# A change to a kernel

A Trainium2 kernel in raw Bass. Each change is traced through the code before it is run; then its result is given, and at the end why.

## The inputs

The reference program's inputs, by name, type and shape:

~~~text
x: float32 [12500, 128]
src: int32 [200000]
dst: int32 [200000]
edge_attr_128: float32 [200000, 128]
L0_gnn_W_atom: float32 [128, 128]
L0_gnn_b_atom: float32 [128]
L0_gnn_W_bond: float32 [128, 128]
L0_gnn_b_bond: float32 [128]
L0_gnn_eps: float32 [3]
L0_gnn_W1: float32 [3, 128, 256]
L0_gnn_b1: float32 [3, 256]
L0_gnn_g1: float32 [3, 256]
L0_gnn_be1: float32 [3, 256]
L0_gnn_W2: float32 [3, 256, 128]
L0_gnn_b2: float32 [3, 128]
L0_gnn_gn: float32 [3, 128]
L0_gnn_bet: float32 [3, 128]
L0_gnn_W_out: float32 [128, 128]
L0_gnn_b_out: float32 [128]
L1_gnn_W_l: float32 [128, 128]
L1_gnn_b_l: float32 [128]
L1_gnn_W_r: float32 [128, 128]
L2_gnn_W: float32 [128, 128]
L2_gnn_A_left: float32 [4, 32, 1]
L2_gnn_A_right: float32 [4, 32, 1]
L2_gnn_residual_projection: float32 [128, 128]
L3_gnn_W_l: float32 [128, 128]
L3_gnn_W_r: float32 [128, 128]
L3_gnn_att: float32 [128]
L3_gnn_bias: float32 [128]
L3_gnn_ln_w: float32 [128]
L3_gnn_ln_b: float32 [128]
~~~

## The kernel

This version passes the check below. Parts that the changes do not touch are left out, as marked.

~~~python
from contextlib import ExitStack, contextmanager
import concourse.bass as bass
from concourse import mybir
P = 128
N, E, D = 12500, 200000, 128
BLOCKS = -(-N // P)
NP = BLOCKS * P
TILES = -(-E // P)
UNROLL = 16
ROUNDS = -(-(TILES + BLOCKS - 1) // UNROLL)
STEPS = ROUNDS * UNROLL
G = 4
JG = UNROLL // G
GROUP = G * P
GROUPS = -(-E // GROUP)
GSTEPS = GROUPS + BLOCKS - 1
KG = -(-GSTEPS // P)
# ... lines 18 to 20 left out
KT = STEPS // P
# ... lines 22 to 27 left out
W = 132
# ... lines 29 to 32 left out
HEADS = 4
HD = 32
# ... lines 35 to 43 left out
ds = bass.ds
# ... lines 45 to 51 left out
def phase(nc, name, sems, soft=()):
    with ExitStack() as ctx:
        names = sems.split() + ["gate"]
        first = SOFT[-1].sem.num + 1
        handles = [nc.alloc_semaphore(f"{name}_{n}", num=first + i) for i, n in enumerate(names)]
        s = {**dict(zip(names, handles)), **dict(zip(dict(soft), SOFT))}
        def sb(n, shape, dt=F32):
            return ctx.enter_context(nc.sbuf_tensor(f"{name}_{n}", shape, dt))
        def ps(n, shape, dt=F32):
            return ctx.enter_context(nc.psum_tensor(f"{name}_{n}", shape, dt))
        with ExitStack() as inner:
            yield (lambda: inner.enter_context(nc.Block())), s, sb, ps
        nc.all_engine_barrier(sems_to_clear=range(first, first + len(names)))
        for c, total in zip(SOFT, dict(soft).values()):
            c.base += total
        for h in handles:
            nc.release_semaphore(h)
def await_(eng, s, sem, value):
    if isinstance(sem, Soft):
        sem, value = sem.sem, value + sem.base
    eng.wait_ge(sem, value)
    eng.sem_inc(s["gate"], 1)
def wait_soft(eng, soft, value):
    eng.wait_ge(soft.sem, soft.base + value)
def along(ap, n):
    return ap.unsqueeze(2).to_broadcast([ap.shape[0], ap.shape[1], n])
def across(ap, k):
    return ap.unsqueeze(1).to_broadcast([ap.shape[0], k, ap.shape[1]])
# ... lines 80 to 234 left out
            nc.vector.tensor_copy(junk[0:1, 0:1], k.zeros[0:1, 0:1]).then_inc(s["rows"], 1)
            dve.wait_ge(s["rows"], 1)
def step_tables(nc, k, name, from_sort):
    with phase(nc, name, "stored split conv turned out tail kept",
               soft=() if from_sort else {"rows": 32 * KT}) as (block, s, sb, ps):
# ... lines 240 to 244 left out
        turned = ps("turned", [P, 2, 4, P])
# ... lines 246 to 255 left out
        else:
# ... lines 257 to 263 left out
                    pool.indirect_dma_start(raw[:, i % n, 0:P], None, k.src_rows, off).then_inc(s["rows"].sem, 16)
                    pool.indirect_dma_start(raw[:, i % n, P:2 * P], None, k.dst_rows, off).then_inc(s["rows"].sem, 16)
                    wait_soft(pool, s["rows"], 32 * (i + 1))
            @blk.sync
            def _(sp):
                line = k.key_dram[1:1 + STEPS * P].rearrange("(i p e) -> i p e", p=P, e=P)
# ... lines 270 to 311 left out
                nc.tensor.transpose(turned[:, i % n, 1, :], val[:, i % n, P:2 * P], k.ident[:, :]).then_inc(s["turned"], 1)
# ... lines 313 to 319 left out
def group_tables(nc, k):
    with phase(nc, "groups", "iota v src grp tabled row_in done cnt sums split turned out",
               soft={"rows": 16 * KG}) as (block, s, sb, ps):
        line_i, line = sb("line_i", [P, GROUPS], I32), sb("line", [P, GROUPS])
# ... lines 324 to 330 left out
        ctl = sb("ctl", [P, KG, 2], I32)
# ... lines 332 to 334 left out
        sums, turned = ps("sums", [P, 512]), ps("turned", [P, 2, G, P])
# ... lines 336 to 345 left out
                    ap=grp_i[:, i:i + 1], axis=0)).then_inc(s["rows"].sem, 16)
# ... lines 347 to 372 left out
        def _(act):
            loc = k.loc[:, :].rearrange("p (s u) -> p s u", u=G)
# ... lines 375 to 454 left out
        before = sb("before", [P, P])
# ... lines 456 to 556 left out
            pool.sem_inc(s["added"], 1)
# ... lines 558 to 560 left out
                nc.gpsimd.tensor_tensor(place[:, :], place[:, :], pick[:, d, :], ALU.add).then_inc(s["added"], 1)
# ... lines 562 to 575 left out
        for q, soft in enumerate(k.scat):
# ... lines 577 to 587 left out
        for soft in k.scat:
# ... lines 589 to 591 left out
def program(nc, t, out):
    def sb(name, shape, dt=F32):
# ... lines 594 to 599 left out
    k.iota_i, k.iota = sb("iota_i", [P, P], I32), sb("iota", [P, P])
# ... lines 601 to 607 left out
    k.idx, k.loc = sb("idx", [P, TW], I32), sb("loc", [P, KG * P * G])
# ... lines 609 to 613 left out
    k.key_dram = nc.dram_tensor("key_dram", (STEPS * P + 2,), I32).ap()
# ... lines 615 to 625 left out
    k.tables_dram = [(nc.dram_tensor(f"idx_dram{n}", (P, TW), I32).ap(),
# ... lines 627 to 668 left out
def node_input(nc, k, t):
    with phase(nc, "nin", "w x_free var std hn turned copied prod v stored used scat_in",
               soft={"x_in": 16 * NR}) as (block, s, sb, ps):
        x, c, sq, h = (sb(n, [P, NB, P]) for n in ("x", "c", "sq", "h"))
        st = sb("st", [P, 4, NB])
# ... lines 674 to 678 left out
        turned, prod = ps("turned", [P, 2, 512]), ps("prod", [P, 2, 512])
# ... lines 680 to 727 left out
        def _(pe):
# ... lines 729 to 731 left out
            with pe.Fori(0, NR) as i:
# ... lines 733 to 736 left out
                await_(pe, s, s["copied"], i + 1)
# ... lines 738 to 762 left out
def mlp(nc, k, t, layer):
    last = layer == L - 1
    with phase(nc, f"mlp{layer}", "w staged turned copied mm1 ev1 bn bn_var bn_std bn_out act1 mm2 ev2 act2 rows done "
               "stored used x_free var std hn turned2 copied2 prod v bnst st_free scat_in",
               soft={"x_in": 16 * NR} if last else ()) as (block, s, sb, ps):
# ... lines 768 to 780 left out
        turned = ps("turned", [P, 2, 512])
# ... lines 782 to 791 left out
            st = sb("st", [P, 4, NB])
# ... lines 793 to 796 left out
        def _(sp):
            sp.dma_start(w1[:, :], t["L0_gnn_W1"][layer]).then_inc(s["w"], 16)
            sp.dma_start(w2[:, :, :], t["L0_gnn_W2"][layer].rearrange("(h p) n -> p h n", p=P)).then_inc(s["w"], 16)
# ... lines 800 to 804 left out
            for n, v in enumerate((t["L0_gnn_b2"], t["L0_gnn_gn"], t["L0_gnn_bet"])):
                sp.dma_start(cols2[:, n:n + 1], v[layer].rearrange("(p a) -> p a", a=1)).then_inc(s["w"], 16)
# ... lines 807 to 841 left out
        def _(pe):
            pe.wait_ge(s["w"], 16 * NW)
            tv, zv, pv = flat(turned[:, :, :]), z, flat(prod[:, :, :])
            with pe.Fori(0, NR) as i:
# ... lines 846 to 849 left out
                await_(pe, s, s["copied"], i + 1)
# ... lines 851 to 887 left out
        def _(act):
            act.sem_inc(s["ev1"], 2)
            act.sem_inc(s["ev2"], 1)
            act.sem_inc(s["rows"], 1)
            act.sem_inc(s["used"], 1)
            act.wait_ge(s["w"], 16 * NW)
            with act.Fori(0, NR) as i:
                await_(act, s, s["turned"], i + 2)
                nc.scalar.copy(zT[:, :], flat(turned[:, :, :])[:, 0:NB * P]).then_inc(s["copied"], 1)
# ... lines 897 to 916 left out
            with act.Fori(0, NR) as i:
# ... lines 918 to 922 left out
                if last:
                    layer_norm_std(nc, s, act, i, st)
                    await_(act, s, s["turned2"], i + 1)
                    nc.scalar.copy(hT2, flat(turned[:, :, :])[:, 0:NB * P]).then_inc(s["copied2"], 1)
        @blk.vector
        def _(dve):
# ... lines 929 to 937 left out
            dve.sem_inc(s["turned"], 1)
# ... lines 939 to 965 left out
            with dve.Fori(0, NR) as i:
# ... lines 967 to 973 left out
                    dve.sem_inc(s["rows"], 1)
# ... lines 975 to 982 left out
                else:
# ... lines 984 to 986 left out
                    nc.vector.tensor_tensor(tab[:, :, :], p, across(rowv[:, 0, :], NB), ALU.add).then_inc(s["rows"], 1)
# ... lines 988 to 993 left out
def ring_counts(lead):
    return {f"gat{q}": 64 * (ROUNDS + (1 if q < lead else 0)) for q in range(JG)}
def gather_ring(nc, s, pool, k, idxs, rows, table, lead, width):
    gat = [s["gat0"], s["gat1"], s["gat2"], s["gat3"]]
    def gather(g, q):
        await_(pool, s, s["idx_ready"], g + 1)
        for u in range(G):
            pool.indirect_dma_start(rows[:, q, u, 0:width], None, table,
                                    bass.IndirectOffsetOnAxis(ap=idxs[:, q, u:u + 1], axis=0)).then_inc(gat[q].sem, 16)
# ... lines 1003 to 1007 left out
    for q in range(JG):
        wait_soft(pool, gat[q], 64 * (ROUNDS + (1 if q < lead else 0)))
def refill(nc, s, k, act, idxs, m, q):
    nc.scalar.copy(idxs[:, q, :], k.idx[:, ds(m * G, G)]).then_inc(s["idx_ready"], 1)
def slot_counts():
    return {f"gat{q}": 64 * len(range(q, GROUPS, RING)) for q in range(RING)}
def some_registers(eng, name, n):
    return [(eng.alloc_register(f"{name}{j}"), eng.alloc_register(f"{name}{j}_held")) for j in range(n)]
def reload(eng, regs, row, lo, hi):
    n = row.shape[1]
    eng.load([loaded for loaded, _ in regs[0:n]], row)
    for j, (loaded, held) in enumerate(regs[0:n]):
        eng.reg_alu(held, loaded, lo[j % len(lo)], ALU.max)
    return [eng.snap(held, min_val=lo[j % len(lo)], max_val=hi[j % len(hi)]) for j, (_, held) in enumerate(regs[0:n])]
CTL = KG * P
def steps_of(eng, regs, k, st):
    n = min(8, GSTEPS - st)
    both = reload(eng, regs, k.blockrow[0:1, CTL + 2 * st:CTL + 2 * (st + n)], (0, 1), (RING - 1, GROUPS))
    return both[0::2], both[1::2]
def blocks_of(dve, regs, k, st):
# ... lines 1028 to 1037 stand in the diff
    a = k.acc[:, ds(block * W, width)]
    if st >= 1:
        dve.wait_ge(s["accd"], st)
    nc.vector.tensor_tensor(a, a, seg[:, st % 4, 0:width], ALU.add).then_inc(s["accd"], 1)
def group_sums(nc, pe, s, seg, hot, msg, st, width, ready):
    pe.wait_ge(s["hot"], st + 1)
    pe.wait_ge(s[ready], st + 1)
    if st >= 4:
        pe.wait_ge(s["accd"], st - 3)
    for u in range(G):
        ins = nc.tensor.matmul(seg[:, st % 4, 0:width], hot[:, st % 4, u, :], msg[:, st % 4, u, 0:width],
                               start=u == 0, stop=u == G - 1)
# ... lines 1050 to 1060 stand in the diff
        @blk.sync
        def _(sp):
            regs = some_registers(sp, f"end{layer}_", 16)
            def load(g):
                sp.dma_start(ring[:, g % RING].rearrange("p u f -> p (u f)"), k.eprime[g]).then_inc(loaded[g % RING], 16)
            for g in range(RING):
                load(g)
            for g in range(GROUPS):
                wait_soft(sp, gat[g % RING], 64 * (g // RING + 1))
                sp.sem_inc(s["ready"], 1)
                f = g - LAG
                if f >= 0 and f + RING < GROUPS:
                    if f % 16 == 0:
                        ends = ends_of(sp, regs, k, f)
                    await_(sp, s, s["added"], ends[f % 16])
                    load(f + RING)
        @blk.gpsimd
        def _(pool):
            for g in range(GROUPS):
                q = g % RING
                pool.wait_ge(loaded[q], 16 * (g // RING + 1))
                for u in range(G):
                    pool.indirect_dma_start(rows[:, q, u, :], None, k.table, bass.IndirectOffsetOnAxis(
                        ap=k.idx[:, g * G + u:g * G + u + 1], axis=0)).then_inc(gat[q].sem, 16)
            for q in range(RING):
# ... lines 1086 to 1094 stand in the diff
                group_sums(nc, pe, s, seg, hot, msg, st, D, "relu")
        @blk.vector
# ... lines 1097 to 1118 stand in the diff
def accumulate(nc, s, dve, k, seg, g, where, width, at, credits=2, between=None, slots=2):
    await_(dve, s, s["seg"], g + 1 + credits)
    for u in range(G):
        a = k.acc[:, ds(where[u] * W, width)]
        dve.wait_ge(s["accd"], g * G + u + slots * G)
        nc.vector.tensor_tensor(a, a, seg[:, at[u]:at[u] + width], ALU.add).then_inc(s["accd"], 1)
        if between:
            between(u)
# ... lines 1127 to 1136 stand in the diff
        def _(sp):
            regs = some_registers(sp, "end_mean", 16)
            for g in range(GROUPS):
                wait_soft(sp, gat[g % RING], 64 * (g // RING + 1))
                sp.sem_inc(s["ready"], 1)
                f = g - LAG
                if f >= 0 and f + RING < GROUPS:
                    if f % 16 == 0:
                        ends = ends_of(sp, regs, k, f)
                    await_(sp, s, s["copied"], ends[f % 16])
                    sp.sem_inc(s["free"], 1)
        @blk.gpsimd
        def _(pool):
            for g in range(GROUPS):
                q = g % RING
                if g >= RING:
                    pool.wait_ge(s["free"], g - RING + 1)
                for u in range(G):
                    pool.indirect_dma_start(rows[:, q, u, 0:P], None, k.table, bass.IndirectOffsetOnAxis(
                        ap=k.idx[:, g * G + u:g * G + u + 1], axis=0)).then_inc(gat[q].sem, 16)
            for q in range(RING):
                wait_soft(pool, gat[q], 64 * len(range(q, GROUPS, RING)))
        @blk.scalar
        def _(act):
            regs = some_registers(act, "ctl_mean", 16)
            act.wait_ge(s["one"], 1)
            for st in range(GSTEPS):
                if st % 8 == 0:
                    slots, groups = steps_of(act, regs, k, st)
                await_(act, s, s["ready"], groups[st % 8])
                if st >= 4:
                    act.wait_ge(s["seg"], st - 3)
                nc.scalar.copy(msg[:, st % 4, :, 0:P + 1],
                               rows[:, ds(slots[st % 8], 1), :, 0:P + 1].rearrange("p a u f -> p (a u) f")
                               ).then_inc(s["copied"], 1)
        @blk.tensor
        def _(pe):
            for st in range(GSTEPS):
                group_sums(nc, pe, s, seg, hot, msg, st, P + 1, "copied")
        @blk.vector
# ... lines 1177 to 1189 stand in the diff
    with phase(nc, "nmean", "w wa var std hn turned copied prod v stored used done staged deg tab_in "
               "moved row top scat_in x_used", soft={"x_in0": 8 * NR, "x_in1": 8 * NR}) as (block, s, sb, ps):
        c, sq, h = (sb(n, [P, NB, P]) for n in ("c", "sq", "h"))
        xs = sb("x", [P, 2, NB, P])
        st = sb("st", [P, 4, NB])
        hT = sb("hT", [P, NB * P])
        tabg = sb("tabg", [P, NB, W])
        res = sb("res", [P, NB, P])
        wl, wrp = sb("wl", [P, P]), sb("wrp", [P, P])
        wcat = sb("wcat", [P, P + 2 * HEADS])
# ... lines 1200 to 1202 left out
        ht = sb("ht", [P, BLOCKS, HEADS])
        padmask = sb("padmask", [P, 1])
        top = sb("top", [P, HEADS])
        topr = sb("topr", [HEADS, 2])
        diag = sb("diag", [HEADS, HEADS])
        topb = sb("topb", [P, HEADS])
        turned, prod = ps("turned", [P, 2, 512]), ps("prod", [P, 2, 512])
        big = ps("big", [P, 3, 512])
        small = ps("small", [P, 512])
        blk = block()
        PER = 3 + LN_VECTOR + 1
        @blk.sync
        def _(sp):
# ... lines 1216 to 1232 left out
            sp.wait_ge(s["moved"], 1)
            sp.dma_start(k.table_gat[(BLOCKS - 1) * P:NP, D:W], ht[:, BLOCKS - 1, :]).then_inc(s["stored"], 16)
# ... lines 1235 to 1247 left out
        def _(dve):
# ... lines 1249 to 1259 left out
            with dve.Fori(0, NR // 2) as r:
                for d in range(2):
# ... lines 1262 to 1268 left out
                    nc.vector.tensor_tensor(h[:, :, :], acc_rows(k, i), along(rdeg[:, :], P), ALU.mult).then_inc(s["staged"], 1)
# ... lines 1270 to 1279 left out
            dve.sem_inc(s["moved"], 1)
# ... lines 1281 to 1295 left out
        def _(act):
            act.sem_inc(s["used"], 1)
            act.sem_inc(s["x_used"], 2)
            with act.Fori(0, NR) as i:
                await_(act, s, s["turned"], 2 * i + 1)
                nc.scalar.copy(hT[:, :], flat(turned[:, :, :])[:, 0:NB * P]).then_inc(s["copied"], 1)
                layer_norm_std(nc, s, act, i, st)
                await_(act, s, s["turned"], 2 * i + 2)
                nc.scalar.copy(hT[:, :], flat(turned[:, :, :])[:, 0:NB * P]).then_inc(s["copied"], 1)
                await_(act, s, s["prod"], 2 * i + 2)
                await_(act, s, s["used"], i + 1)
                nc.scalar.copy(tabg[:, 0:6, :].rearrange("p (q r) c -> p q r c", r=3),
                               big[:, 0:2, 0:3 * (P + 8)].rearrange("p q (r c) -> p q r c", r=3)[:, :, :, 0:W])
                nc.scalar.copy(tabg[:, 6:7, :], big[:, 2:3, 0:W]).then_inc(s["tab_in"], 1)
                nc.scalar.copy(k.hsn[:, ds(i * NB, NB), :][:, 0:6, 0:HEADS].rearrange("p (q r) h -> p q r h", r=3),
                               big[:, 0:2, 0:3 * (P + 8)].rearrange("p q (r c) -> p q r c", r=3)[:, :, :, W:W + HEADS])
                nc.scalar.copy(k.hsn[:, ds(i * NB + 6, 1), 0:HEADS], big[:, 2:3, W:W + HEADS]).then_inc(s["done"], 1)
                nc.scalar.copy(res[:, :, :], blocks(flat(prod[:, :, :])[:, 0:NB * P])).then_inc(s["done"], 1)
        @blk.tensor
        def _(pe):
# ... lines 1316 to 1318 left out
            with pe.Fori(0, NR) as i:
# ... lines 1320 to 1323 left out
                await_(pe, s, s["copied"], 2 * i + 1)
# ... lines 1325 to 1332 left out
                await_(pe, s, s["copied"], 2 * i + 2)
# ... lines 1334 to 1338 left out
                ins.then_inc(s["prod"], 1)
                await_(pe, s, s["done"], 3 * i + 3)
            pe.wait_ge(s["top"], 1)
            nc.tensor.transpose(small[0:HEADS, 0:P], top[:, :], k.ident[:, :]).then_inc(s["row"], 1)
            pe.wait_ge(s["top"], 2)
# ... lines 1344 to 1357 stand in the diff
        blk = block()
        @blk.gpsimd
        def _(pool):
            gather_ring(nc, s, pool, k, idxs, rows, k.table_gat, 2, W)
        @blk.tensor
        def _(pe):
            def turn(g, j):
                await_(pe, s, s["hot"], g + 1)
                await_(pe, s, s["copied"], g + 1)
                for u in range(G):
                    ins = nc.tensor.transpose(turned[:, j % 2, u * P:(u + 1) * P], hot[:, j % 4, u, :], k.ident[:, :])
                ins.then_inc(s["turned"], 1)
            def left_scores(g, j, where):
                await_(pe, s, s["copied"], g + 3)
                await_(pe, s, s["score"], g + 1)
                for u in range(G):
                    ins = nc.tensor.matmul(left[:, j % 2, u * 8:(u + 1) * 8], hotT[:, j % 2, u, :],
                                           k.hsn[:, ds(where[u], 1), :].rearrange("p b h -> p (b h)"),
                                           start=True, stop=True)
# ... lines 1377 to 1383 stand in the diff
                                           start=True, stop=True)
                ins.then_inc(s["seg"], 1)
            pe.sem_inc(s["seg"], 4)
            where, _ = load_registers(pe, k.blockrow[0:1, 0:3 * G], "pb0", 0, BLOCKS - 1)
            turn(0, 0)
# ... lines 1389 to 1402 left out
        def _(act):
            def copy_turned(g, j):
                d = j % 2
                await_(act, s, s["turned"], g + 1)
                await_(act, s, s["left"], g + 1)
                nc.scalar.copy(hotT[:, d], turned[:, d].rearrange("p (u e) -> p u e", e=P)).then_inc(s["copied"], 1)
            def weights_of(g, j):
# ... lines 1410 to 1418 stand in the diff
            for m in range(JG):
                refill(nc, s, k, act, idxs, m, m)
            for m in range(3):
                copy_turned(m, m)
            for m in range(2):
# ... lines 1424 to 1427 left out
                    g = r * JG + j
                    copy_turned(g + 3, j + 3)
                    weights_of(g + 2, j + 2)
                    next_indices(g + 2, j + 2)
        @blk.vector
# ... lines 1433 to 1439 stand in the diff
                lv = left[:, d, 0:G * 8].rearrange("p (u c) -> p u c", c=8)
                if n == 0:
                    await_(dve, s, s["left"], g + 3)
                    await_(dve, s, gat[j % JG], (r + j // JG) * 64 + 64)
                    nc.vector.tensor_tensor(t0[:, d], rows[:, j % JG, :, P:W], lv[:, :, 0:HEADS], ALU.add
                                            ).then_inc(s["score_step"], 1)
                elif n == 1:
                    await_(dve, s, s["score_step"], 2 * g + 1)
                    nc.vector.scalar_tensor_tensor(sc[:, d], t0[:, d], 0.2, t0[:, d], ALU.mult, ALU.max
                                                   ).then_inc(s["score_step"], 1)
                elif n == 2:
                    await_(dve, s, s["score_step"], 2 * g + 2)
                    nc.vector.tensor_tensor(ex[:, d], sc[:, d], lv[:, :, HEADS:8], ALU.subtract).then_inc(s["sc"], 1)
                else:
                    await_(dve, s, s["score"], g + 2)
# ... lines 1455 to 1466 stand in the diff
            for m in range(2):
                for n in range(4):
                    score_step(0, m, m, n)
                scale(m, m)
            with dve.Fori(0, ROUNDS) as r:
                where, _ = load_registers(dve, k.blockrow[0:1, ds(r * UNROLL, UNROLL)], "b_gat", 0, BLOCKS - 1)
                for j in range(JG):
                    g = r * JG + j
                    one_hot(g + 3, j + 3)
                    score_step(r, g + 2, j + 2, 0)
                    def next_scores(u):
                        if u < 3:
                            score_step(r, g + 2, j + 2, u + 1)
                    accumulate(nc, s, dve, k, seg[:, j % 2], g, where[j * G:(j + 1) * G], W, at, 4, next_scores)
                    scale(g + 2, j + 2)
            dve.wait_ge(s["accd"], STEPS + 2 * G)
            dve.wait_ge(s["score"], ROUNDS * JG + 4)
def node_gat(nc, k, t):
    with phase(nc, "ngat", "w once row top var std hn turned copied prod v stored used done right_read low "
               "expd x_used", soft={"x_in0": 16 * NR, "x_in1": 16 * NR}) as (block, s, sb, ps):
        c, sq, h = (sb(n, [P, NB, P]) for n in ("c", "sq", "h"))
        xs, ress = sb("x", [P, 2, NB, P]), sb("res", [P, 2, NB, P])
        st = sb("st", [P, 4, NB])
        hT = sb("hT", [P, NB * P])
        tab = sb("tab", [P, NB, P])
        wl, wr, att = sb("wl", [P, P]), sb("wr", [P, P]), sb("att", [P, P])
        e1, den = sb("e1", [P, NB, HEADS]), sb("den", [P, NB, HEADS])
# ... lines 1494 to 1496 left out
        turned, prod = ps("turned", [P, 2, 512]), ps("prod", [P, 2, 512])
        right = ps("right", [P, 2, 512])
        small = ps("small", [P, 512])
        blk = block()
        PER = 7 + LN_VECTOR + 4
        @blk.sync
        def _(sp):
            sp.dma_start(wl[:, :], t["L3_gnn_W_l"]).then_inc(s["w"], 16)
            sp.dma_start(wr[:, :], t["L3_gnn_W_r"]).then_inc(s["w"], 16)
            sp.dma_start(att[:, :], row_vector(t["L3_gnn_att"])).then_inc(s["w"], 16)
# ... lines 1507 to 1525 left out
        def _(dve):
# ... lines 1527 to 1537 left out
            with dve.Fori(0, NR // 2) as r:
                for d in range(2):
# ... lines 1540 to 1564 left out
                    then(nc.vector.tensor_tensor(sq[:, :, :], sq[:, :, :], across(att[:, :], NB), ALU.mult))
# ... lines 1566 to 1570 left out
        def _(act):
            act.sem_inc(s["used"], 1)
            act.sem_inc(s["x_used"], 2)
            with act.Fori(0, NR) as i:
                await_(act, s, s["low"], 2 * i + 1)
                nc.scalar.activation(e1[:, :, :], e1[:, :, :], ACT.Exp).then_inc(s["expd"], 1)
                await_(act, s, s["low"], 2 * i + 2)
                nc.scalar.activation(sq[:, :, :], sq[:, :, :], ACT.Exp).then_inc(s["expd"], 1)
                layer_norm_std(nc, s, act, i, st)
                await_(act, s, s["turned"], i + 1)
                nc.scalar.copy(hT[:, :], flat(turned[:, :, :])[:, 0:NB * P]).then_inc(s["copied"], 1)
                await_(act, s, s["prod"], i + 1)
                await_(act, s, s["used"], i + 1)
                nc.scalar.copy(tab[:, :, :], blocks(flat(prod[:, :, :])[:, 0:NB * P])).then_inc(s["done"], 1)
                await_(act, s, s["right_read"], i + 1)
                nc.scalar.copy(k.xr[:, ds(i * (NB * P), NB * P)], flat(right[:, :, :])[:, 0:NB * P]).then_inc(s["done"], 1)
        @blk.tensor
        def _(pe):
# ... lines 1589 to 1594 left out
            with pe.Fori(0, NR) as i:
# ... lines 1596 to 1599 left out
                await_(pe, s, s["copied"], i + 1)
                for b in range(NB):
                    nc.tensor.matmul(pv[:, b * P:(b + 1) * P], hT[:, b * P:(b + 1) * P], wl[:, :],
                                     start=True, stop=True)
                    ins = nc.tensor.matmul(rv[:, b * P:(b + 1) * P], hT[:, b * P:(b + 1) * P], wr[:, :],
                                           start=True, stop=True)
                ins.then_inc(s["prod"], 1)
                await_(pe, s, s["done"], 2 * i + 2)
def edges_logits(nc, k, t):
    with phase(nc, "logit", "w st0 st1 st2 st3 idx_ready hot turned copied mm moved leaky dots "
               "sums d", soft=ring_counts(1)) as (block, s, sb, ps):
        rows = sb("rows", [P, JG, G, P])
        idxs = sb("idxs", [P, JG, G], I32)
        hot, hotT = sb("hot", [P, 4, G, P]), sb("hotT", [P, 2, G, P])
        m, lk = sb("m", [P, 2, G, P]), sb("lk", [P, 2, G, P])
        lg = sb("lg", [P, 2, G])
        att = sb("att", [P, P])
        turned, mm, own = ps("turned", [P, 2, 512]), ps("mm", [P, 2, 512]), ps("own", [P, 2, 512])
        gat = [s["gat0"], s["gat1"], s["gat2"], s["gat3"]]
        sto = [s["st0"], s["st1"], s["st2"], s["st3"]]
        blk = block()
        @blk.sync
        def _(sp):
            sp.dma_start(att[:, :], row_vector(t["L3_gnn_att"])).then_inc(s["w"], 16)
            def store(r, g, j):
                await_(sp, s, gat[j], r * 64 + 64)
# ... lines 1626 to 1637 left out
        def _(pe):
            def turn(g, j):
                await_(pe, s, s["hot"], g + 1)
                await_(pe, s, s["copied"], g + 1)
                for u in range(G):
                    ins = nc.tensor.transpose(turned[:, j % 2, u * P:(u + 1) * P], hot[:, j % 4, u, :], k.ident[:, :])
                ins.then_inc(s["turned"], 1)
            def sides(r, g, j, where):
                d = j % 2
                await_(pe, s, s["copied"], g + 3)
                await_(pe, s, s["d"], g + 1)
                await_(pe, s, gat[j % JG], (r + j // JG) * 64 + 64)
                for u in range(G):
                    o = mm[:, d, u * P:(u + 1) * P]
# ... lines 1652 to 1655 left out
                ins.then_inc(s["mm"], 1)
            pe.sem_inc(s["turned"], 4)
# ... lines 1658 to 1668 left out
        def _(act):
            def copy_turned(g, j):
                d = j % 2
                await_(act, s, s["turned"], g + 5)
                await_(act, s, s["mm"], g + 1)
                nc.scalar.copy(hotT[:, d], turned[:, d].rearrange("p (u e) -> p u e", e=P)).then_inc(s["copied"], 1)
            def move(r, g, j):
                d = j % 2
                await_(act, s, s["mm"], g + 3)
                await_(act, s, s["leaky"], g + 1)
                nc.scalar.copy(m[:, d], mm[:, d].rearrange("p (u f) -> p u f", f=P)).then_inc(s["moved"], 1)
                await_(act, s, sto[j % JG], (r + j // JG) * 16 + 16)
                refill(nc, s, k, act, idxs, g + JG, j % JG)
            act.sem_inc(s["copied"], 2)
            act.sem_inc(s["mm"], 2)
            act.sem_inc(s["leaky"], 2)
# ... lines 1685 to 1689 left out
            with act.Fori(0, ROUNDS) as r:
                for j in range(JG):
                    g = r * JG + j
                    copy_turned(g + 2, j + 2)
                    move(r, g + 1, j + 1)
        @blk.vector
        def _(dve):
            def one_hot(g, j):
                await_(dve, s, s["turned"], g + 1)
                nc.vector.tensor_tensor(hot[:, j % 4], across(k.iota[:, :], G), along(k.loc[:, ds(g * G, G)], P),
                                        ALU.is_equal).then_inc(s["hot"], 1)
            def logits(g, j):
                d = j % 2
                await_(dve, s, s["moved"], g + 1)
                nc.vector.scalar_tensor_tensor(lk[:, d], m[:, d], 0.2, m[:, d], ALU.mult, ALU.max).then_inc(s["leaky"], 1)
                await_(dve, s, s["leaky"], g + 3)
                nc.vector.tensor_tensor(lk[:, d], lk[:, d], across(att[:, :], G), ALU.mult).then_inc(s["dots"], 1)
                await_(dve, s, s["dots"], g + 1)
                nc.vector.tensor_reduce(lg[:, d], lk[:, d], AX, ALU.add).then_inc(s["sums"], 1)
                await_(dve, s, s["sums"], g + 1)
                nc.vector.tensor_tensor(k.dlog[:, ds(g * G, G)], lg[:, d], own[:, d, 0:G], ALU.subtract
                                        ).then_inc(s["d"], 1)
            dve.sem_inc(s["d"], 2)
            dve.wait_ge(s["w"], 16)
            for q in range(3):
                one_hot(q, q)
            with dve.Fori(0, ROUNDS) as r:
                for j in range(JG):
                    g = r * JG + j
                    one_hot(g + 3, j + 3)
                    logits(g, j)
            dve.wait_ge(s["d"], ROUNDS * JG + 2)
def segment_maxima(nc, k):
    with phase(nc, "segmax", "v turned moved line keys back seg got ret exped row carry neg") as (block, s, sb, ps):
# ... lines 1724 to 1731 left out
        turned = ps("turned", [P, 2, 512])
        small = ps("small", [P, 512])
        small2 = ps("small2", [P, 512])
        blk = block()
        @blk.sync
        def _(sp):
# ... lines 1738 to 1740 left out
            sp.wait_ge(s["moved"], KT)
            sp.dma_start(k.line_dram.rearrange("(i p e) -> p i e", p=P, e=P), lines[:, :, :]).then_inc(s["line"], 16)
            sp.wait_ge(s["line"], 16)
            sp.dma_start(d[:, :], k.line_dram.rearrange("(q c) -> q c", q=P)).then_inc(s["back"], 16)
            sp.wait_ge(s["seg"], 1)
# ... lines 1746 to 1750 left out
        def _(dve):
# ... lines 1752 to 1756 left out
            then(nc.vector.tensor_scalar(valid[:, :], k.loc[:, 0:STEPS], 0.0, None, ALU.is_ge))
            then(nc.vector.scalar_tensor_tensor(valid[:, :], k.loc[:, 0:STEPS], float(P - 1), valid[:, :],
# ... lines 1759 to 1782 left out
            dve.sem_inc(s["seg"], 1)
            for i in range(KT):
                dve.wait_ge(s["turned"], KT + i + 1)
                nc.vector.tensor_copy(fwd[:, i * P:(i + 1) * P], turned[:, i % 2, 0:P]).then_inc(s["moved"], 1)
            dve.wait_ge(s["moved"], 2 * KT)
# ... lines 1788 to 1792 left out
        def _(act):
            for i in range(KT):
                act.wait_ge(s["turned"], i + 1)
                nc.scalar.copy(lines[:, i, :], turned[:, i % 2, 0:P]).then_inc(s["moved"], 1)
            act.wait_ge(s["neg"], 1)
            nc.scalar.activation(k.we[:, 0:STEPS, 0], d[:, :], ACT.Exp).then_inc(s["exped"], 1)
            nc.scalar.activation(k.we[:, 0:STEPS, 1], fwd[:, :], ACT.Exp, scale=-1.0).then_inc(s["exped"], 1)
            act.wait_ge(s["exped"], 2)
        @blk.tensor
        def _(pe):
            pe.wait_ge(s["v"], 3)
            for i in range(KT):
                if i >= 2:
                    pe.wait_ge(s["moved"], i - 1)
                nc.tensor.transpose(turned[:, i % 2, 0:P], d[:, i * P:(i + 1) * P], k.ident[:, :]).then_inc(s["turned"], 1)
# ... lines 1808 to 1816 left out
            pe.wait_ge(s["moved"], KT)
            for i in range(KT):
                if i >= 2:
                    pe.wait_ge(s["moved"], KT + i - 1)
                nc.tensor.transpose(turned[:, i % 2, 0:P], lines[:, i, :], k.ident[:, :]).then_inc(s["turned"], 1)
def edges_sum(nc, k):
    with phase(nc, "wsum", "in0 in1 in2 in3 hot cols scaled seg accd") as (block, s, sb, ps):
        rows = sb("rows", [P, JG, G * P])
        x = sb("x", [P, 4, G, W])
        hot = sb("hot", [P, 4, G, P])
        seg = ps("seg", [P, 4, 1024])
# ... lines 1828 to 1831 left out
        def _(sp):
            def load(g, j):
                await_(sp, s, s["scaled"], g + 1)
# ... lines 1835 to 1841 left out
        def _(act):
            def scale(r, g, j):
                d = j % 4
                await_(act, s, ins_[j % JG], (r + j // JG) * 16 + 16)
                await_(act, s, s["seg"], g + 1)
                wv = k.we[:, ds(g * G, G), :]
                nc.scalar.copy(x[:, d, :, P:P + 2], wv).then_inc(s["cols"], 1)
# ... lines 1849 to 1852 left out
                ins.then_inc(s["scaled"], 1)
            act.sem_inc(s["scaled"], JG)
# ... lines 1855 to 1859 left out
        def _(pe):
            pe.sem_inc(s["seg"], 4)
            with pe.Fori(0, ROUNDS) as r:
                for j in range(JG):
                    g, d = r * JG + j, j % 4
                    await_(pe, s, s["hot"], G * g + G)
                    await_(pe, s, s["scaled"], g + JG + 1)
                    await_(pe, s, s["accd"], g * G + G)
# ... lines 1868 to 1870 left out
                    ins.then_inc(s["seg"], 1)
        @blk.vector
        def _(dve):
            def one_hot(g, j, u):
                if u == 0:
                    await_(dve, s, s["seg"], g + 1)
                nc.vector.tensor_scalar(hot[:, j % 4, u, :], k.iota[:, :], k.loc[:, ds(g * G + u, 1)], None,
                                        ALU.is_equal).then_inc(s["hot"], 1)
            dve.sem_inc(s["accd"], 4 * G)
# ... lines 1880 to 1888 left out
            dve.wait_ge(s["accd"], STEPS + 4 * G)
def node_out(nc, k, t, out):
    with phase(nc, "nout", "w used v once tot row sqd sq_sum rooted stored dst_free done", soft={"x_in": 32 * NR}) as (block, s, sb, ps):
# ... lines 1892 to 1896 left out
        part = sb("part", [P, BLOCKS])
# ... lines 1898 to 1921 left out
        def _(dve):
# ... lines 1923 to 1929 left out
            with dve.Fori(0, NR) as i:
                then = Chain(dve, s, s["v"], i, PER)
                deg = k.deg[:, ds(i * NB, NB)]
                one = lambda f: acc_rows(k, i, 1, f).rearrange("p b a -> p (b a)")
# ... lines 1934 to 1951 left out
            nc.vector.tensor_reduce(tot[:, 0:1], part[:, :], AX, ALU.add).then_inc(s["tot"], 1)
# ... lines 1953 to 1986 left out
def move_tables(nc, k, name, to_dram, order):
    with phase(nc, name, "moved") as (block, s, sb, ps):
        idx, loc, row = k.tables_dram[order]
# ... lines 1990 to 1994 left out
        def _(sp):
            for a, b in pairs:
                if to_dram:
                    sp.dma_start(a, b).then_inc(s["moved"], 16)
                else:
                    sp.dma_start(b, a).then_inc(s["moved"], 16)
            sp.wait_ge(s["moved"], 16 * len(pairs))
def layers(nc, k, t, out):
    node_input(nc, k, t)
    for layer in range(L):
# ... lines 2005 to 2040 left out
        rows = np.pad(np.asarray(inputs[name]), (0, TPAD * P - E), constant_values=pad).reshape(TPAD, P)
# ... lines 2042 to 2051 left out
~~~

## The check

Each version is built for the chip and then run in the instruction-level simulator with its race detector on. The run must end, and the outputs must be finite and agree with the reference within bounds. A version can fail by a data race, a semaphore race, a deadlock, NaN or inf, wrong values, a read of memory that it has not written, or a refusal by the build. The simulator fills memory that was never written with NaN and refuses most reads of bytes that still belong to an earlier tile. The race detector takes semaphore waits and drains, with what follows from them, as order. Queue order serves between TensorE's matmuls and transposes, except in the row-tile case below; on another engine it does not order a compute instruction's write after an earlier compute instruction's read, whatever the distance. It also counts as data races, when nothing orders them, two engines on one PSUM bank and 32-partition quadrant, reads included; two matmuls from different row tiles of one tiling mode into one bank and quadrant; and two Pool instructions in which different Q7 cores both read or both write the same 16 partitions, the cores being counted from each operand's start partition. A wait on an engine's compute instruction covers its earlier compute instructions. Most reads of SBUF or PSUM bytes last written under another tensor's name are refused, padding included.

## Change 1, to the kernel above

~~~diff
--- before.py
+++ after.py
@@ -1028,10 +1028,10 @@
     return reload(dve, regs, k.blockrow[0:1, st:min(GSTEPS, st + 16)], (0,), (BLOCKS - 1,))
 def ends_of(sp, regs, k, g):
     return reload(sp, regs, k.tilerow[0:1, g:min(GROUPS, g + 16)], (1,), (GSTEPS,))
-def group_hot(nc, k, dve, s, hot, st):
+def group_hot(nc, k, dve, s, hot, line, st):
     if st >= 4:
         dve.wait_ge(s["seg"], st - 3)
-    nc.vector.tensor_tensor(hot[:, st % 4], across(k.iota[:, :], G), along(k.loc[:, st * G:(st + 1) * G], P),
+    nc.vector.tensor_tensor(hot[:, st % 4], across(line, G), along(k.loc[:, st * G:(st + 1) * G], P),
                             ALU.is_equal).then_inc(s["hot"], 1)
 def group_accumulate(nc, k, dve, s, seg, st, block, width):
     dve.wait_ge(s["seg"], st + 1)
@@ -1050,11 +1050,11 @@
     ins.then_inc(s["seg"], 1)
 def edges_gine(nc, k, layer):
     with phase(nc, f"gine{layer}", "in0 in1 in2 in3 in4 in5 in6 in7 in8 in9 in10 in11 in12 in13 in14 in15 "
-               "ready hot added relu seg accd", soft=slot_counts()) as (block, s, sb, ps):
+               "ready lined hot copied added relu seg accd", soft=slot_counts()) as (block, s, sb, ps):
         ring = sb("ring", [P, RING, G, P])
         rows = sb("rows", [P, RING, G, P])
         hot, msg = sb("hot", [P, 4, G, P]), sb("msg", [P, 4, G, P])
-        seg = ps("seg", [P, 4, 512])
+        seg, pre, line = ps("seg", [P, 4, 512]), ps("pre", [P, 2, 512]), ps("line", [P, 512])
         loaded = [s[f"in{q}"] for q in range(RING)]
         gat = [s[f"gat{q}"] for q in range(RING)]
         blk = block()
@@ -1086,9 +1086,23 @@
                 wait_soft(pool, gat[q], 64 * len(range(q, GROUPS, RING)))
         @blk.scalar
         def _(act):
+            ctls = some_registers(act, f"ctl{layer}_", 16)
+            held = [None, None]
+            def copy_product(st):
+                if st % 8 == 0:
+                    held[0], held[1] = steps_of(act, ctls, k, st)
+                await_(act, s, s["ready"], held[1][st % 8])
+                if st >= 2:
+                    act.wait_ge(s["added"], st - 1)
+                nc.scalar.copy(pre[:, st % 2, :], ring[:, ds(held[0][st % 8], 1)].rearrange("p a u f -> p (a u f)")
+                               ).then_inc(s["copied"], 1)
+            copy_product(0)
+            copy_product(1)
             for st in range(GSTEPS):
                 act.wait_ge(s["added"], st + 1)
                 nc.scalar.activation(msg[:, st % 4], msg[:, st % 4], ACT.Relu).then_inc(s["relu"], 1)
+                if st + 2 < GSTEPS:
+                    copy_product(st + 2)
         @blk.tensor
         def _(pe):
             for st in range(GSTEPS):
@@ -1097,22 +1111,24 @@
         def _(dve):
             regs = some_registers(dve, f"blk{layer}_", 16)
             ctls = some_registers(dve, f"ctl{layer}_", 16)
-            def add(st, slot, group):
-                await_(dve, s, s["ready"], group)
+            def add(st, slot):
+                dve.wait_ge(s["copied"], st + 1)
                 if st >= 4:
                     dve.wait_ge(s["seg"], st - 3)
-                nc.vector.tensor_tensor(msg[:, st % 4], ring[:, ds(slot, 1)].rearrange("p a u f -> p (a u) f"),
-                                        rows[:, ds(slot, 1)].rearrange("p a u f -> p (a u) f"), ALU.add
+                nc.vector.tensor_tensor(msg[:, st % 4], rows[:, ds(slot, 1)].rearrange("p a u f -> p (a u) f"),
+                                        pre[:, st % 2, :].rearrange("p (u f) -> p u f", f=P), ALU.add
                                         ).then_inc(s["added"], 1)
+            nc.vector.tensor_copy(line[:, 0:P], k.iota[:, :]).then_inc(s["lined"], 1)
+            dve.wait_ge(s["lined"], 1)
             for st in range(-3, GSTEPS):
                 if st >= 0 and st % 16 == 0:
                     where = blocks_of(dve, regs, k, st)
                 n = st + 3
                 if n < GSTEPS:
                     if n % 8 == 0:
-                        slots, groups = steps_of(dve, ctls, k, n)
-                    group_hot(nc, k, dve, s, hot, n)
-                    add(n, slots[n % 8], groups[n % 8])
+                        slots, _ = steps_of(dve, ctls, k, n)
+                    group_hot(nc, k, dve, s, hot, line[:, 0:P], n)
+                    add(n, slots[n % 8])
                 if st >= 0:
                     group_accumulate(nc, k, dve, s, seg, st, where[st % 16], D)
             dve.wait_ge(s["accd"], GSTEPS)
@@ -1127,10 +1143,10 @@
 def bank_at(width):
     return [(u // 2) * 512 + (u % 2) * 256 for u in range(G)]
 def edges_mean(nc, k):
-    with phase(nc, "mean", "ready free one hot copied seg accd", soft=slot_counts()) as (block, s, sb, ps):
+    with phase(nc, "mean", "ready free one lined hot copied seg accd", soft=slot_counts()) as (block, s, sb, ps):
         rows = sb("rows", [P, RING, G, W])
         hot, msg = sb("hot", [P, 4, G, P]), sb("msg", [P, 4, G, W])
-        seg = ps("seg", [P, 4, 512])
+        seg, line = ps("seg", [P, 4, 512]), ps("line", [P, 512])
         gat = [s[f"gat{q}"] for q in range(RING)]
         blk = block()
         @blk.sync
@@ -1177,13 +1193,15 @@
         def _(dve):
             regs = some_registers(dve, "blk_mean", 16)
             nc.vector.memset(rows[:, :, :, P:P + 1], 1.0).then_inc(s["one"], 1)
+            nc.vector.tensor_copy(line[:, 0:P], k.iota[:, :]).then_inc(s["lined"], 1)
+            dve.wait_ge(s["lined"], 1)
             for st in range(3):
-                group_hot(nc, k, dve, s, hot, st)
+                group_hot(nc, k, dve, s, hot, line[:, 0:P], st)
             for st in range(GSTEPS):
                 if st % 16 == 0:
                     where = blocks_of(dve, regs, k, st)
                 if st + 3 < GSTEPS:
-                    group_hot(nc, k, dve, s, hot, st + 3)
+                    group_hot(nc, k, dve, s, hot, line[:, 0:P], st + 3)
                 group_accumulate(nc, k, dve, s, seg, st, where[st % 16], P + 1)
             dve.wait_ge(s["accd"], GSTEPS)
 def node_mean(nc, k, t):
@@ -1344,14 +1362,16 @@
             nc.tensor.matmul(small[:, P:P + HEADS], k.ones[0:HEADS, :], diag[:, :], start=True, stop=True
                              ).then_inc(s["row"], 1)
 def edges_gat(nc, k):
-    with phase(nc, "gat", "idx_ready hot turned copied left sc score_step score exped scaled seg accd",
+    with phase(nc, "gat", "idx_ready hot turned copied left sc score_step score exped scaled seg accd lined",
                soft=ring_counts(2)) as (block, s, sb, ps):
         rows = sb("rows", [P, JG, G, W])
         idxs = sb("idxs", [P, JG, G], I32)
         hot, hotT = sb("hot", [P, 4, G, P]), sb("hotT", [P, 2, G, P])
         t0, sc, ex = (sb(n, [P, 2, G, HEADS]) for n in ("t0", "sc", "ex"))
         part = sb("part", [P, 2, G, W])
-        turned, left = ps("turned", [P, 2, 512]), ps("left", [P, 2, 512])
+        turned, left = ps("turned", [P, 2, 512]), ps("left", [P, 2, 256])
+        aux = ps("aux", [P, 512])
+        line, share = aux[:, 0:P], aux[:, P:P + 2 * G * HEADS].rearrange("p (d u h) -> p d u h", d=2, h=HEADS)
         seg = ps("seg", [P, 2, 1024])
         gat = [s["gat0"], s["gat1"], s["gat2"], s["gat3"]]
         at = bank_at(W)
@@ -1377,7 +1397,8 @@
                 ins.then_inc(s["left"], 1)
             def segment_sums(g, j):
                 d = j % 2
-                await_(pe, s, s["scaled"], g + 1)
+                await_(pe, s, s["scaled"], g + 3)
+                await_(pe, s, s["exped"], 2 * g + 2)
                 await_(pe, s, s["accd"], g * G + G)
                 for u in range(G):
                     ins = nc.tensor.matmul(seg[:, d, at[u]:at[u] + W], hot[:, j % 4, u, :], part[:, d, u, :],
@@ -1410,9 +1431,11 @@
                 d = j % 2
                 await_(act, s, s["sc"], g + 1)
                 await_(act, s, s["seg"], g + 3)
+                await_(act, s, s["scaled"], g + 1)
+                nc.scalar.activation(share[:, d], ex[:, d], ACT.Exp).then_inc(s["exped"], 1)
                 nc.scalar.activation(part[:, d, :, P:W], ex[:, d], ACT.Exp).then_inc(s["exped"], 1)
             def next_indices(g, j):
-                await_(act, s, s["scaled"], g + 1)
+                await_(act, s, s["scaled"], g + 3)
                 refill(nc, s, k, act, idxs, g + JG, j % JG)
             act.sem_inc(s["copied"], 2)
             act.sem_inc(s["left"], 2)
@@ -1433,7 +1456,7 @@
         def _(dve):
             def one_hot(g, j):
                 await_(dve, s, s["seg"], g + 1)
-                nc.vector.tensor_tensor(hot[:, j % 4], across(k.iota[:, :], G), along(k.loc[:, ds(g * G, G)], P),
+                nc.vector.tensor_tensor(hot[:, j % 4], across(line, G), along(k.loc[:, ds(g * G, G)], P),
                                         ALU.is_equal).then_inc(s["hot"], 1)
             def score_step(r, g, j, n):
                 d = j % 2
@@ -1455,12 +1478,15 @@
                     nc.vector.tensor_tensor(k.smax[:, :], k.smax[:, :], sc[:, d].rearrange("p u h -> p (u h)"),
                                             ALU.max).then_inc(s["score"], 1)
             def scale(g, j):
-                await_(dve, s, s["exped"], g + 1)
+                await_(dve, s, s["exped"], 2 * g + 2)
                 hv = rows[:, j % JG, :, 0:P].rearrange("p u (h c) -> p u h c", c=HD)
                 ov = part[:, j % 2, :, 0:P].rearrange("p u (h c) -> p u h c", c=HD)
-                wv = part[:, j % 2, :, P:W].unsqueeze(3).to_broadcast([P, G, HEADS, HD])
+                wv = share[:, j % 2].unsqueeze(3).to_broadcast([P, G, HEADS, HD])
                 nc.vector.tensor_tensor(ov, hv, wv, ALU.mult).then_inc(s["scaled"], 1)
+            nc.vector.tensor_copy(line, k.iota[:, :]).then_inc(s["lined"], 1)
+            dve.wait_ge(s["lined"], 1)
             dve.sem_inc(s["score"], 2)
+            dve.sem_inc(s["scaled"], 2)
             dve.sem_inc(s["accd"], 2 * G)
             for m in range(3):
                 one_hot(m, m)
~~~

### Trace

1. The diff, hunk by hunk.
- `group_hot`: takes `line` in place of `k.iota` as first input of the `is_equal`.
- `edges_gine` head: semaphores `lined`, `copied`; PSUM `pre` [P,2,512] and `line` [P,512] beside `seg` [P,4,512].
- gine ScalarE: `copy_product` copies a `ring` slot into `pre[:, st % 2]`, waits on `ready` and `added`, increments `copied`.
- gine VectorE: `add` waits on `copied` instead of `ready` and reads `pre` instead of `ring`; `line` is filled once.
- `edges_mean`: semaphore `lined`, PSUM `line`, filled once, passed to `group_hot`.
- `edges_gat` head: `left` shrinks from [P,2,512] to [P,2,256]; new `aux` [P,512] holds `line` and `share`.
- `segment_sums`: `scaled` wait becomes g+3, new wait `exped` 2g+2.
- `weights_of`: new wait `scaled` g+1, a second Exp into `share`; `next_indices` waits `scaled` g+3.
- gat VectorE: `one_hot` reads `line`; `scale` waits `exped` 2g+2 and reads `share`; `scaled` starts at 2.

2. PSUM space. The tensors take the default dtype F32, so 512 columns are 2048 bytes, one bank. gine: 4+2+1 = 7 banks. mean: 4+1 = 5. gat: `turned` 4096, `left` 2·256·4 = 2048, `aux` 2048, `seg` 2·1024·4 = 8192 bytes, total 16384 bytes, exactly the 16 KiB of a partition. Each size is a whole number of banks, so it fits: `turned` banks 0-1, `left` bank 2, `aux` bank 3, `seg` banks 4-7 in allocation order.

3. Operand legality. The Trainium skill, page "PSUM — Partial Sum Buffer", states that VectorE and ScalarE may write PSUM with 4-byte dtypes and that a VectorE instruction takes at most one tensor input from PSUM. `group_hot` and `one_hot`: `line` in PSUM, `k.loc` in SBUF. `add`: `rows` in SBUF, `pre` in PSUM. `scale`: `hv` in SBUF, `wv` in PSUM. All writes are fp32. `pre[:, st % 2, :]` has 512 columns against G·P = 512; `share` is columns 128 to 160 of `aux`, 2·4·4 = 32. Every operand is legal.

4. `line` in gine and mean: written by `tensor_copy(line[:, 0:P], k.iota[:, :]).then_inc(s["lined"], 1)`, then `dve.wait_ge(s["lined"], 1)` before the first `group_hot`. Only VectorE touches that bank and only the written 128 columns are read.

5. `pre` in gine. Is a half overwritten while VectorE reads it? `copy_product(0)` writes half 0, `copy_product(1)` half 1. `copy_product(2)` writes half 0 after `act.wait_ge(s["added"], 1)`, the completion of `add(0)`, the last reader of half 0. For st = 100 the wait is `added` ≥ 99, that is `add(98)`, same half. `add(st)` waits `copied` ≥ st+1, the completion of copy st. The halves are separate banks, so copy st+1 beside `add(st)` does not collide. GROUPS = ceil(200000/512) = 391, BLOCKS = 98, GSTEPS = 488; the last copy is st = 487, issued at loop trip 485, and `add(487)` waits for 488 = the total.

6. The removed `ready` wait on VectorE guarded `rows` and `ring`. ScalarE now runs `await_(act, s, s["ready"], held[1][st % 8])` before copy st, and `add(st)` waits on that copy, so the gather into `rows` is still ordered before the add. The reload of `ring` waits `added` ≥ `ends[...]`, and each add follows its copy, so ScalarE's read of `ring` is covered. `held` is reloaded at st = 0, 8, ...; copies come in rising st, so indices match. Whether the name `ctl{layer}_` used on two engines clashes is not shown by the printed lines.

7. Deadlock in gine? VectorE issues add(0), add(1), add(2) and add(3) before the first accumulate. add(2) needs `copied` ≥ 3; ScalarE issues copy 2 after `added` ≥ 1 and relu(0). add(3) needs copy 3, after `added` ≥ 2. Each ScalarE wait on `added` names an add that does not depend on it; these waits form no cycle.

8. Counts in gat. `scaled` = 2 + finished scales, so g+3 means scale(g) done, as the old g+1 did; g+1 in `weights_of` means scale(g−2), the last reader of `share[:, d]`. `exped` rises by 2 per group, so 2g+2 means both Exp of group g. The counts agree. Lines 1389-1402 and 1424-1427 are left out.

9. `left` now has both halves in bank 2: half 0 at bytes 0-1023, half 1 at bytes 1024-2047. Writer: TensorE, `left_scores(g)`, all 128 partitions, after `copied` ≥ g+3 and `score` ≥ g+1. `score` starts at 2 and rises once per group at n = 3, so `score` ≥ g+1 means score step 3 of group g−2. Readers: VectorE, `score_step` n = 0 and n = 2, through `lv`, after `left` ≥ g+3. Are the matmuls of group 1 ordered against the reads of group 0? `left_scores(1)` needs `score` ≥ 2, met by `dve.sem_inc(s["score"], 2)`, and `copied` ≥ 4, the completion of `copy_turned(1)`. That copy waits `turned` ≥ 2 and `left` ≥ 2; `turn(1)` waits `hot` ≥ 2, that is `one_hot(1)`, issued before any `score_step`. None of these follows VectorE's reads for group 0. Those reads wait `left` ≥ 3, the completion of `left_scores(0)` only. So `left_scores(1)` writing half 1 and `score_step(0, 0, 0, 0)` reading half 0 have no order from printed waits. With [P,2,512] they were in two banks; now they share bank 2 on all four quadrants. The PSUM page cited above states that two engines on one bank and quadrant collide even at disjoint columns, and the check counts this as a data race. The same pair recurs for every g and g+1.

10. `aux`, bank 3: ScalarE writes `share[:, d]` in `weights_of(g)`; VectorE reads `line` in `one_hot` and `share` in `scale`. `weights_of(2)` waits `sc` ≥ 3, `seg` ≥ 5, `scaled` ≥ 3. On VectorE, trip g = 0 runs `one_hot(3)`, score steps of group 2 (step 2 raises `sc` to 3), then `scale(2)`, which waits `exped` ≥ 6, both Exp of group 2. `one_hot(3)` is covered by the `sc` wait, since a wait covers earlier instructions of the engine; `one_hot(4)` comes after the `exped` ≥ 6 wait. `scale(1)` precedes the `sc` = 3 increment and is covered as well. Between the `sc` increment and the `exped` wait VectorE touches `smax`, `sc`, `acc` and `seg` only. In the prologue the same pattern holds for groups 0 and 1, and the fill of `line` precedes `sc` = 1. This shared bank is ordered.

11. `part[:, d, :, P:W]` written by ScalarE stays behind `seg` ≥ g+3, and TensorE reads it behind `exped` ≥ 2g+2. The two Exp read `ex[:, d]` and write different memories.

12. Weighing. gine and mean close on their waits, PSUM fits to the byte, and `aux` is ordered. The fault is step 9: TensorE's write of one half of `left` and VectorE's read of the other half in one bank with no wait between them, from groups 0 and 1 of `edges_gat` on. The missing order holds on every schedule, and the printed waits were written for a two-bank buffer. A build refusal earlier is possible only through unseen builder behaviour. The forecast is a data race, a PSUM bank conflict on `left`.

Verdict before the run: it fails with a data race (chance of passing: 6 in 100).

### Result

The version failed with a data race.

~~~text
PsumBankConflict: PSUM bank conflict (core 0): DVE READ(gat_left) and the earlier PE WRITE(gat_left) both use PSUM bank 2, partitions 0-31, and nothing orders them: the earlier instruction is PE instruction #11276 and engine DVE is only synchronized with PE instructions through #11268.
Prior Instruction I-140862 :  PE Matmult out=[dt.float32@gat_left_set+280:[[512, 128], [1, 8]]] in=[dt.float32@hsn_set:R[PE_tmp_140860][[784, 128], [1, 8]], dt.float32@gat_hotT_set+896:[[1024, 128], [1, 128]]] start_tensor_calc=True stop_tensor_calc=True tile_size=(128, 128) tile_position=(0, 0)  update:S[gat_left]++1
Current Instruction I-141381 : DVE TensorTensor out=[dt.float32@gat_t0_set:[[32, 128], [1, 16]]] in=[dt.float32@gat_rows_set+128:[[2112, 128], [132, 4], [1, 4]], dt.float32@gat_left_set:[[512, 128], [8, 4], [1, 4]]] op=AluOpType.add  update:S[gat_score_step]++1
~~~

## Trying a fix

Step 9 found it: the PE Matmult at `gat_left` column 280 (#11276) is group 1's last matmul, the DVE add is group 0's first score step, synchronized only through #11268. `left_scores` must wait for group g−1's readers: one bank tolerates no lead, and no ninth bank exists.

~~~diff
--- before.py
+++ after.py
@@ -1390,5 +1390,5 @@
             def left_scores(g, j, where):
                 await_(pe, s, s["copied"], g + 3)
-                await_(pe, s, s["score"], g + 1)
+                await_(pe, s, s["score"], g + 2)
                 for u in range(G):
                     ins = nc.tensor.matmul(left[:, j % 2, u * 8:(u + 1) * 8], hotT[:, j % 2, u, :],
~~~

`score` starts at 2, so g+2 means step 3 of group g−1 is finished, and the wait covers both earlier reads of `left`. Group 0 passes at once. Deadlock is the risk, since lines 1389 to 1402 are left out: if TensorE issued scores for g+3 before the sums of g, `accumulate` could never start. Eight instructions between #11268 and #11276 suggest a turn, then scores one group behind, which likely leaves group g+2 in trip g, and that order closes. Chance of passing: 86 in 100.

The patched version passed the check.

The patch cures the fault: the run confirms that `left_scores(g)` now follows both VectorE reads of group g−1 and that no deadlock follows, though the version was not run on a chip. It gives up the overlap of these matmuls with the previous group's score steps; `sc` ≥ g would cover the last read. The forecast's "Eight instructions between" is false: seven lie between, and its loop order was a guess at left-out lines.

## Why change 1 failed

The deciding rule comes from the message and from the Trainium skill, page "PSUM — Partial Sum Buffer": two engines must be ordered per bank and quadrant, whatever the columns. The `score` wait also stands in the passing kernel, where it allows a lead of one group; there `[P, 2, 512]` gave each half its own bank. A chip could be harmed too: where the accesses overlap in time, that page reports `PSUM_COLLISION`, status 1004, and wrong reads (not run).

The trace in hindsight. Step 9 decided it. Its "recurs for every g and g+1" and step 12's "holds on every schedule" rested on the left-out TensorE loop; the message confirms one pair. The doubts of steps 6 and 12 about the name `ctl{layer}_` and a build refusal are settled: the version built and ran. Step 10's finding that `aux` is ordered agrees with the last run, since the patched version keeps `aux` and passed.

To carry over. When a double-buffered PSUM tensor is shrunk so that its halves share a 2 KiB bank, check that one engine's accesses to one half are ordered against another engine's accesses to the other half, reads included, unless they lie in different 32-partition quadrants; waits written per half may no longer suffice.
